# Attention phase: token normalisation, transpose and hi/lo split rescheduled into the value projection

A Trainium2 kernel in raw Bass, reviewed for correctness before it was run.

## The reference

~~~python
import numpy as np
import jax
import jax.numpy as jnp
def _softmax(x, axis=-1):
    return jax.nn.softmax(x, axis=axis)
def _gelu(x):
    return jax.nn.gelu(x, approximate=True)
def _silu(x):
    return jax.nn.silu(x)
def _sigmoid(x):
    return jax.nn.sigmoid(x)
def _layernorm(x, axis=-1, eps=1e-05):
    m = jnp.mean(x, axis=axis, keepdims=True)
    v = jnp.var(x, axis=axis, keepdims=True)
    return (x - m) / jnp.sqrt(v + eps)
def _scatter_add(tgt, idx, src, axis=0):
    return tgt.at[idx].add(src)
def _segment_sum(src, seg, n):
    return jax.ops.segment_sum(src, seg, n)
kernel_name = 'mk_xattn_ffn_d1_seqx_r4_12dc73'
def setup_inputs(seed: int=0):
    np.random.seed(seed)
    _w = jnp.asarray
    def _rec_inputs():
        import jax
        import jax.numpy as jnp
        _rk = jax.random.key(seed)
        x = 7.22e-05 + 1 * jax.random.normal(jax.random.fold_in(_rk, 1), (32, 128, 256), jnp.float32)
        _lenS = 128 - jax.random.randint(jax.random.fold_in(_rk, 7), (32,), 0, max(1, 128 // 4) + 1, jnp.int32)
        _lenS2 = 128 - jax.random.randint(jax.random.fold_in(_rk, 8), (32,), 0, max(1, 128 // 4) + 1, jnp.int32)
        _ctx_768P = jax.random.normal(jax.random.fold_in(_rk, 11), (32, 16, 192), jnp.float32)
        _ctx_768c = jax.random.dirichlet(jax.random.fold_in(_rk, 511), 0.3 * jnp.ones((16,), jnp.float32), (32, 128))
        _ctx_768t = jnp.einsum('bsk,bkd->bsd', _ctx_768c, _ctx_768P)
        _ctx_768t = _ctx_768t * jax.lax.rsqrt(jnp.mean(jnp.square(_ctx_768t)) + 1e-12) * 0.953939
        ctx_768 = 2.09791e-05 + 1.00001 * (_ctx_768t + 0.3 * jax.random.normal(jax.random.fold_in(_rk, 611), (32, 128, 192), jnp.float32))
        return (x, ctx_768)
    x, ctx_768 = _rec_inputs()
    def _L0_xattn_setup():
        import jax, jax.numpy as jnp
        import numpy as np
        HEADS = 16
        DIM_HEAD = 64
        key = jax.random.key(seed)
        ks = jax.random.split(key, 7)
        B, Nq, Dq = (4, 512, 256)
        Nk, Dc = (256, 192)
        inner = HEADS * DIM_HEAD
        sq = 1.0 / np.sqrt(Dq)
        sc = 1.0 / np.sqrt(Dc)
        si = 1.0 / np.sqrt(inner)
        return {'x': jax.random.normal(ks[0], (B, Nq, Dq), dtype=jnp.float32), 'context': jax.random.normal(ks[1], (B, Nk, Dc), dtype=jnp.float32), 'Wq': jax.random.normal(ks[2], (Dq, inner), dtype=jnp.float32) * sq, 'Wk': jax.random.normal(ks[3], (Dc, inner), dtype=jnp.float32) * sc, 'Wv': jax.random.normal(ks[4], (Dc, inner), dtype=jnp.float32) * sc, 'Wo': jax.random.normal(ks[5], (inner, Dq), dtype=jnp.float32) * si, 'bo': jax.random.normal(ks[6], (Dq,), dtype=jnp.float32) * 0.01}
    _L0_xattn_all = _L0_xattn_setup()
    _L0_xattn_in = {k: v for k, v in _L0_xattn_all.items() if k in ('Wq', 'Wk', 'Wv', 'Wo', 'bo')}
    del _L0_xattn_all
    def _L0_ffn_setup():
        import jax, jax.numpy as jnp
        import numpy as np
        D = 256
        H = 1024
        E = 8
        B = 2
        T = 512
        LN_EPS = 1e-05
        def _layer_norm(r, gamma, beta):
            mu = jnp.mean(r, axis=-1, keepdims=True)
            var = jnp.mean(jnp.square(r - mu), axis=-1, keepdims=True)
            return (r - mu) * jax.lax.rsqrt(var + LN_EPS) * gamma + beta
        key = jax.random.key(seed)
        ks = jax.random.split(key, 9)
        s_in = 1.0 / np.sqrt(D)
        s_hid = 1.0 / np.sqrt(H)
        x = jax.random.normal(ks[0], (B, T, D), dtype=jnp.float32)
        Wg = jax.random.uniform(ks[1], (D, E), jnp.float32, -s_in, s_in)
        bg = jax.random.uniform(ks[2], (E,), jnp.float32, -s_in, s_in)
        W1 = jax.random.uniform(ks[3], (E, D, H), jnp.float32, -s_in, s_in)
        b1 = jax.random.uniform(ks[4], (E, H), jnp.float32, -s_in, s_in)
        W2 = jax.random.uniform(ks[5], (E, H, D), jnp.float32, -s_hid, s_hid)
        b2 = jax.random.uniform(ks[6], (E, D), jnp.float32, -s_hid, s_hid)
        gamma = jnp.ones((D,), jnp.float32)
        beta = jnp.zeros((D,), jnp.float32)
        return {'x': x, 'Wg': Wg, 'bg': bg, 'W1': W1, 'b1': b1, 'W2': W2, 'b2': b2, 'gamma': gamma, 'beta': beta}
    _L0_ffn_all = _L0_ffn_setup()
    _L0_ffn_in = {k: v for k, v in _L0_ffn_all.items() if k in ('Wg', 'bg', 'W1', 'b1', 'W2', 'b2', 'gamma', 'beta')}
    del _L0_ffn_all
    return {'x': x, 'ctx_768': ctx_768, 'L0_xattn_Wq': _L0_xattn_in['Wq'], 'L0_xattn_Wk': _L0_xattn_in['Wk'], 'L0_xattn_Wv': _L0_xattn_in['Wv'], 'L0_xattn_Wo': _L0_xattn_in['Wo'], 'L0_xattn_bo': _L0_xattn_in['bo'], 'L0_ffn_Wg': _L0_ffn_in['Wg'], 'L0_ffn_bg': _L0_ffn_in['bg'], 'L0_ffn_W1': _L0_ffn_in['W1'], 'L0_ffn_b1': _L0_ffn_in['b1'], 'L0_ffn_W2': _L0_ffn_in['W2'], 'L0_ffn_b2': _L0_ffn_in['b2'], 'L0_ffn_gamma': _L0_ffn_in['gamma'], 'L0_ffn_beta': _L0_ffn_in['beta']}
def reference(x, ctx_768, L0_xattn_Wq, L0_xattn_Wk, L0_xattn_Wv, L0_xattn_Wo, L0_xattn_bo, L0_ffn_Wg, L0_ffn_bg, L0_ffn_W1, L0_ffn_b1, L0_ffn_W2, L0_ffn_b2, L0_ffn_gamma, L0_ffn_beta):
    import jax
    import jax.numpy as jnp
    def _L0_xattn_ref(x, context, Wq, Wk, Wv, Wo, bo):
        import jax, jax.numpy as jnp
        import numpy as np
        HEADS = 16
        DIM_HEAD = 64
        B, Nq, _ = x.shape
        Nk = context.shape[1]
        h, dh = (HEADS, DIM_HEAD)
        q = (x @ Wq).reshape(B, Nq, h, dh)
        k = (context @ Wk).reshape(B, Nk, h, dh)
        v = (context @ Wv).reshape(B, Nk, h, dh)
        scale = 1.0 / jnp.sqrt(jnp.asarray(dh, dtype=x.dtype))
        scores = jnp.einsum('bqhd,bkhd->bhqk', q, k) * scale
        attn = jax.nn.softmax(scores, axis=-1)
        out = jnp.einsum('bhqk,bkhd->bqhd', attn, v).reshape(B, Nq, h * dh)
        return out @ Wo + bo
    def _L0_ffn_ref(x, Wg, bg, W1, b1, W2, b2, gamma, beta):
        import jax, jax.numpy as jnp
        import numpy as np
        D = 256
        H = 1024
        E = 8
        B = 2
        T = 512
        LN_EPS = 1e-05
        def _layer_norm(r, gamma, beta):
            mu = jnp.mean(r, axis=-1, keepdims=True)
            var = jnp.mean(jnp.square(r - mu), axis=-1, keepdims=True)
            return (r - mu) * jax.lax.rsqrt(var + LN_EPS) * gamma + beta
        logits = jnp.einsum('btd,de->bte', x, Wg) + bg
        top2_vals, top2_idx = jax.lax.top_k(logits, 2)
        scores = jax.nn.softmax(top2_vals, axis=-1)
        onehot = jax.nn.one_hot(top2_idx, E, dtype=x.dtype)
        combine = jnp.einsum('btk,btke->bte', scores, onehot)
        h = jnp.einsum('btd,edh->bteh', x, W1) + b1[None, None]
        h = jax.nn.gelu(h, approximate=False)
        y = jnp.einsum('bteh,ehd->bted', h, W2) + b2[None, None]
        out = jnp.einsum('bted,bte->btd', y, combine)
        return _layer_norm(x + out, gamma, beta)
    x = x + _L0_xattn_ref(_layernorm(x, axis=-1), ctx_768, L0_xattn_Wq, L0_xattn_Wk, L0_xattn_Wv, L0_xattn_Wo, L0_xattn_bo)
    x = x + _L0_ffn_ref(_layernorm(x, axis=-1), L0_ffn_Wg, L0_ffn_bg, L0_ffn_W1, L0_ffn_b1, L0_ffn_W2, L0_ffn_b2, L0_ffn_gamma, L0_ffn_beta)
    return x
_drawn_inputs = setup_inputs
def setup_inputs(seed=0):
    import zlib
    import numpy as np
    out = dict(_drawn_inputs(seed))
    spreads = {'L0_ffn_gamma': (1.0, 0.2), 'L0_ffn_beta': (0.0, 0.1)}
    factors = {'L0_xattn_bo': 5.381, 'L0_ffn_bg': 4.153, 'L0_ffn_b1': 8.0, 'L0_ffn_b2': 8.0}
    for name, (base, spread) in spreads.items():
        noise = np.random.default_rng([zlib.crc32(name.encode()), seed]).standard_normal(out[name].shape)
        drawn = base * np.exp(spread * noise) if base else spread * noise
        out[name] = jnp.asarray(drawn.astype(out[name].dtype))
    for name, factor in factors.items():
        out[name] = (out[name] * factor).astype(out[name].dtype)
    return out
~~~

## The kernel before

This version passed the check below.

Parts that the change does not touch are left out, as marked.

~~~python
from contextlib import ExitStack
import concourse.bass as bass
from concourse import mybir
F32 = mybir.dt.float32
F32R = mybir.dt.float32r
BF16 = mybir.dt.bfloat16
I32 = mybir.dt.int32
U32 = mybir.dt.uint32
ALU = mybir.AluOpType
ACT = mybir.ActivationFunctionType
AX_X = mybir.AxisListType.X
P = 128
B, D, DC = 32, 256, 192
HEADS, DH = 16, 64
INNER = HEADS * DH
GB = 4
GT = GB * P
NG = B // GB
NM = INNER // P
KD = D // P
E, H = 8, 1024
KH = H // P
REGION = B * P + P
SLOTS = (2 * B * P + E * (P - 1)) // P + 1
RING = 2
WIDE = KD * H
TILE_BITS = 7
assert KD * H == KH * D and 1 << TILE_BITS == P
EPS = 1e-5
CELLS = 16
RSQRT_SEED = 0x5F3759DF
def pair_bank_order(gate):
    order = [f"v{j}" for j in range(2 * GB)] + ["q0", "k0", "q1", "k1"]
    for m in range(NM):
        if gate and m != RANK_STEP:
            order += ROUTING_STEPS.get(m, [])
        if m >= 2:
            order.append(f"o{m - 2}")
        if gate and m == RANK_STEP:
            order += ROUTING_STEPS[m]
        if m < NM - 2:
            order += [f"q{m + 2}", f"k{m + 2}"]
    return order + [f"o{NM - 2}", f"o{NM - 1}"]
Z_STEP, LOGITS_STEP, RANK_STEP = 2, 3, 5
ROUTING_STEPS = {Z_STEP: ["z0", "z1"], LOGITS_STEP: ["logits"], RANK_STEP: ["rank"]}
EARLY = range(6)
LATE = range(6, NM)
SCATTER_STEPS = {5: [(0, 0), (0, 1)], 6: [(1, 0), (1, 1), (2, 0)], 7: [(2, 1), (3, 0), (3, 1)]}
FIRST, LATER, LAST = pair_bank_order(False), pair_bank_order(True), ["z0", "z1", "logits", "rank"]
assert len(FIRST) % 2 == 0 and len(LATER) % 2 == 0
def pair_bank(name, g):
    if isinstance(g, int) and g == 0:
        at, before = FIRST.index(name), 0
    elif isinstance(g, int) and g == NG:
        at, before = LAST.index(name), len(FIRST) // 2 + (NG - 1) * (len(LATER) // 2)
    else:
        at, before = LATER.index(name), g * (len(LATER) // 2) + (len(FIRST) - len(LATER)) // 2
    return at % 2, before + at // 2
def is_first(g):
    return isinstance(g, int) and g == 0
def build(nc, x, ctx_in, Wq, Wk, Wv, Wo, bo, Wg, bg, W1, b1, W2, b2, gamma, beta, out):
    x2_dram = nc.dram_tensor("x2_dram", (B * P, D), F32).ap()
    z_dram = nc.dram_tensor("z_dram", (B * P, D), F32).ap()
    routed_in = nc.dram_tensor("routed_in", (E * REGION + P, D), F32).ap()
    routed_out = nc.dram_tensor("routed_out", (SLOTS * P, D), F32).ap()
    with ExitStack() as whole:
        def keep(name, shape, dt):
            return whole.enter_context(nc.sbuf_tensor(name, shape, dt))
# ... lines 69 to 87 left out
def rsqrt_and_shift(nc, link, mv, t, rstd, shift):
    v, a = t[:, 0:GB], t[:, GB:2 * GB]
    link(nc.vector.tensor_scalar(v, mv[:, :, 1], EPS, None, ALU.add))
    link(nc.vector.tensor_scalar(a.bitcast(I32), v.bitcast(I32), 1, None, ALU.logical_shift_right))
    link(nc.vector.tensor_scalar(rstd.bitcast(I32), a.bitcast(I32), -1.0, float(RSQRT_SEED),
                                 ALU.mult, ALU.add))
# ... lines 94 to 101 left out
def attention(nc, x, ctx_in, Wq, Wk, Wv, Wo, bo, Wg, bg, x2_dram, z_dram, routed_in,
              ident, places_all, weights_all, chosen_sum, ones_b, cells):
    with ExitStack() as ctx:
        def sb(name, shape, dt=F32):
            return ctx.enter_context(nc.sbuf_tensor(name, shape, dt))
        def psum(name, shape):
            return ctx.enter_context(nc.psum_tensor(name, shape, F32))
        def sem(name):
            return ctx.enter_context(nc.semaphore(name))
# ... lines 111 to 177 left out
        def filled(eng, name, g):
            b, n = pair_bank(name, g)
            eng.wait_ge(full[b], n + 1)
            return b
        def drained(eng, name, g, taken=None):
            b, n = pair_bank(name, g)
            if b != taken:
                eng.wait_ge(free[b], n + 1)
        @block.sync
        def _(sp):
# ... lines 188 to 205 left out
            sp.wait_ge(x2_ready, GB * NG)
            last = (NG - 1) * GT
            sp.dma_start(x2_dram[last:last + GT, :].rearrange("(b p) d -> p b d", p=P), x2[:, :, :]).then_inc(x2_stored, 16)
            sp.wait_ge(z_ready, NG)
            sp.dma_start(z_dram[last:last + GT, :].rearrange("(b p) d -> p b d", p=P), z[:, :, :]).then_inc(z_stored, 16)
            sp.wait_ge(x2_stored, 16 * NG)
            sp.wait_ge(z_stored, 16 * NG)
        @block.gpsimd
        def _(pool):
# ... lines 215 to 230 left out
            def group(g):
# ... lines 232 to 235 left out
                for b in range(GB):
                    last = pool.tensor_scalar(xn[:, b, :], xin[:, b, :], rstd1[:, b:b + 1], shift1[:, b:b + 1], ALU.mult, ALU.add)
                last.then_inc(xn_ready, 1)
            def residual(g):
                if not is_first(g):
# ... lines 241 to 243 left out
            def normalise_out(g):
# ... lines 245 to 249 left out
                for b in range(GB):
                    last = pool.tensor_scalar(z[:, b, :], x2[:, b, :], rstd2[:, b:b + 1], shift2[:, b:b + 1], ALU.mult, ALU.add)
                last.then_inc(z_ready, 1)
            def scatter(g, picks):
                if picks[0] == (0, 0):
                    pool.wait_ge(places_ready, g)
                    carry(pool, cells[:, 2, :])
                for b, k in picks:
                    pool.indirect_dma_start(
                        out=routed_in, out_offset=bass.IndirectOffsetOnAxis(ap=places[:, b, k:k + 1], axis=0),
                        in_=z[:, b, :], in_offset=None).then_inc(scattered, 16)
            def steps(g, ms):
                for m in ms:
                    for a in range(2):
                        pool.wait_ge(rec_ready, g * (2 * NM) + 2 * m + a + 1)
                        pool.tensor_tensor(probs[:, m % 2, a, :, :], probs[:, m % 2, a, :, :],
                                           row_rec[:, a, :].unsqueeze(2).to_broadcast([P, GB, P]), ALU.mult).then_inc(p_ready, 1)
                    if m in SCATTER_STEPS and not is_first(g):
                        scatter(g, SCATTER_STEPS[m])
            def turn(g):
                group(g)
                steps(g - 1 if isinstance(g, int) else pool.snap(g - 1), LATE)
                normalise_out(g)
                residual(g)
                steps(g, EARLY)
            group(0)
            residual(0)
            steps(0, EARLY)
            turn(1)
            with pool.Fori(2, NG) as g:
                turn(g)
            steps(NG - 1, LATE)
            normalise_out(NG)
            scatter(NG, [(b, k) for b in range(GB) for k in range(2)])
            pool.wait_ge(scattered, 16 * 2 * GB * NG)
        @block.scalar
        def _(act):
            def halves(n):
                return stage[:, n % 2, 0:INNER], stage[:, n % 2, INNER:2 * INNER]
            act.dma_start(stage[:, 0, 0:INNER], Wv[0:P, :]).then_inc(w_in[0], 16)
            act.dma_start(stage[0:DH, 0, INNER:], Wv[P:DC, :]).then_inc(w_in[0], 16)
            act.dma_start(stage[DH:P, 0, INNER:], Wv[P:DC, :]).then_inc(w_in[0], 16)
# ... lines 292 to 296 left out
            act.dma_start(wg[:, :, :], Wg.rearrange("(k p) e -> p k e", p=P)).then_inc(small_in, 16)
            for n, (hi, end) in enumerate(((wv_hi, wv_end), (wk_hi, wk_end))):
                act.wait_ge(w_in[n], 48)
                nc.scalar.activation(hi[:, :], halves(n)[0], ACT.Copy).then_inc(w_hi, 1)
                nc.scalar.activation(end[:, :], halves(n)[1], ACT.Copy).then_inc(w_hi, 1)
            act.wait_ge(w_ready, 1)
            act.dma_start(stage[:, 0, :].rearrange("p (k n) -> p k n", k=KD), Wq.rearrange("(k p) n -> p k n", p=P)).then_inc(w_in[2], 16)
            act.wait_ge(w_ready, 2)
            act.dma_start(stage[:, 1, :].rearrange("p (k n) -> p k n", k=NM), Wo.rearrange("(k p) n -> p k n", p=P)).then_inc(w_in[3], 16)
            act.wait_ge(w_in[2], 16)
            nc.scalar.activation(wq_hi[:, :, :].rearrange("p k n -> p (k n)"), stage[:, 0, :], ACT.Copy).then_inc(w_hi, 1)
            act.wait_ge(w_in[3], 16)
            nc.scalar.activation(wo_hi[:, :, :].rearrange("p k n -> p (k n)"), stage[:, 1, :], ACT.Copy).then_inc(w_hi, 1)
            def queries_keys(g, m):
                if not (is_first(g) and m < 2):
                    act.wait_ge(s_full, g * NM + m - 1)
                b = filled(act, f"q{m}", g)
                nc.scalar.activation(qT[:, m % 2, :], pair[:, b, :], ACT.Copy, scale=DH ** -0.5).then_inc(free[b], 1)
                b = filled(act, f"k{m}", g)
                nc.scalar.activation(kT[:, m % 2, :], pair[:, b, :], ACT.Copy).then_inc(free[b], 1)
            def group(g):
                for j in range(2 * GB):
                    b = filled(act, f"v{j}", g)
                    nc.scalar.activation(v[:, j // 2, 512 * (j % 2):512 * (j % 2) + 512], pair[:, b, :], ACT.Copy).then_inc(free[b], 1)
                queries_keys(g, 0)
                queries_keys(g, 1)
            def inputs_hi(g):
                for k, hi in enumerate((cT_hi, cT_end_hi)):
                    act.wait_ge(c_full, 2 * g + k + 1)
                    nc.scalar.activation(hi[:, :], t_flat[:, k, :], ACT.Copy).then_inc(cT_hi_ready, 1)
                for k in range(KD):
                    act.wait_ge(x_full, KD * g + k + 1)
                    nc.scalar.activation(xT_hi[:, k, :], t_flat[:, k, :], ACT.Copy).then_inc(xT_hi_ready, 1)
            def steps(g, ms):
                gate = not is_first(g)
                for m in ms:
                    if gate and m == Z_STEP:
                        routed_tokens_out(g)
                    if m >= 2:
                        outputs_hi(g, m - 2)
                    exponentials(g, m, 0)
                    if m >= 1:
                        probs_out(g, m - 1)
                    exponentials(g, m, 1)
                    if m < NM - 2:
                        queries_keys(g, m + 2)
                    if gate and m == LOGITS_STEP + 1:
                        routing_odds(g)
            def exponentials(g, m, a):
                act.wait_ge(shifted, g * (2 * NM) + 2 * m + a + 1)
                nc.scalar.activation(probs[:, m % 2, a, :, :], probs[:, m % 2, a, :, :], ACT.Exp).then_inc(expd, 1)
            def end(g):
                outputs_hi(g, NM - 2)
                probs_out(g, NM - 1)
# ... lines 351 to 368 left out
            group(0)
            steps(0, EARLY)
            with act.Fori(1, NG) as g:
                last = act.snap(g - 1)
                steps(last, LATE)
                end(last)
                inputs_hi(g)
                group(g)
                steps(g, EARLY)
            steps(NG - 1, LATE)
            end(NG - 1)
            routed_tokens_out(NG)
            routing_odds(NG)
        @block.vector
        def _(dve):
            for n, (lo, hi, end) in enumerate(((wv_lo, wv_hi, wv_end), (wk_lo, wk_hi, wk_end))):
                dve.wait_ge(w_hi, 2 * n + 2)
                nc.vector.tensor_tensor(lo[:, :], stage[:, n, 0:INNER], hi[:, :].bitcast(F32), ALU.subtract)
                nc.vector.tensor_tensor(end[DH:P, :], stage[DH:P, n, INNER:], end[DH:P, :].bitcast(F32), ALU.subtract).then_inc(w_ready, 1)
            def late_weights():
                dve.wait_ge(w_hi, 5)
# ... lines 390 to 394 left out
            def statistics(link, src):
# ... lines 396 to 401 left out
                link(i)
            def norm1(g, link):
                dve.wait_ge(x_in, g * 16 + 16)
                if not is_first(g):
                    dve.wait_ge(xn_ready, g)
                statistics(link, xin)
                rsqrt_and_shift(nc, link, mv, tmp, rstd1[:, :], shift1[:, :]).then_inc(norm1_ready, 1)
            def norm2(g, link):
                dve.wait_ge(x2_ready, GB * g)
                if not (isinstance(g, int) and g == 1):
                    dve.wait_ge(z_ready, g - 1)
                statistics(link, x2)
                rsqrt_and_shift(nc, link, mv, tmp, rstd2[:, :], shift2[:, :]).then_inc(norm2_ready, 1)
            def outputs_lo(g, m):
                b = pair_bank(f"o{m}", g)[0]
                dve.wait_ge(oT_hi_ready, g * NM + m + 1)
                i = nc.vector.tensor_tensor(oT_lo[:, m, :], pair[:, b, :], oT_hi[:, m, :].bitcast(F32), ALU.subtract)
                i.then_inc(free[b], 1)
            def inputs_lo(g):
                for k, (lo, hi, rows) in enumerate(((cT_lo, cT_hi, P), (cT_end_lo, cT_end_hi, DH))):
                    dve.wait_ge(cT_hi_ready, 2 * g + k + 1)
                    nc.vector.tensor_tensor(lo[0:rows, :], t_flat[0:rows, k, :], hi[0:rows, :].bitcast(F32), ALU.subtract).then_inc(cT_ready, 1)
                for k in range(KD):
                    dve.wait_ge(xT_hi_ready, KD * g + k + 1)
                    nc.vector.tensor_tensor(xT_lo[:, k, :], t_flat[:, k, :], xT_hi[:, k, :].bitcast(F32), ALU.subtract).then_inc(xT_ready, 1)
            def steps(g, link, ms):
                gate = not is_first(g)
                for m in ms:
                    n = g * (2 * NM) + 2 * m
                    if gate and m == LOGITS_STEP:
                        routing_in(g, m)
                    dve.wait_ge(s_full, g * NM + m + 1)
                    if not (is_first(g) and m < 2):
                        dve.wait_ge(t_full, n - 2)
                    for a in range(2):
                        link(nc.vector.tensor_reduce(row_max[:, a, :], s_ps[:, m % 2, a, :, :], AX_X, ALU.max))
                        nc.vector.tensor_tensor(probs[:, m % 2, a, :, :], s_ps[:, m % 2, a, :, :],
                                                row_max[:, a, :].unsqueeze(2).to_broadcast([P, GB, P]), ALU.subtract).then_inc(shifted, 1)
                        if a == 0 and m >= 2:
                            outputs_lo(g, m - 2)
                    if gate and m == RANK_STEP:
                        routing_in(g, m)
                    for a in range(2):
# ... lines 445 to 449 left out
                    if gate:
                        routing(g, m, link)
            def end(g):
                outputs_lo(g, NM - 2)
                outputs_lo(g, NM - 1)
# ... lines 455 to 468 left out
            def routing(g, m, link):
# ... lines 470 to 484 left out
                    for t in range(1, GB):
                        link(nc.vector.tensor_tensor(sums[:, t, :], sums[:, t - 1, :], chosen[:, t - 1, :], ALU.add))
                    i = nc.vector.tensor_tensor(chosen_sum[:, :], sums[:, GB - 1, :], chosen[:, GB - 1, :], ALU.add)
                    i.then_inc(chosen_ready, 1)
                if m == RANK_STEP:
                    drained(dve, "rank", g)
                    link(nc.vector.tensor_tensor(place2[:, :, :, :], picks[:, :, :, :],
                                                 place[:, :, :].unsqueeze(2).to_broadcast([P, GB, 2, E]), ALU.mult))
                    link(nc.vector.tensor_reduce(place_f[:, :, :], place2[:, :, :, :], AX_X, ALU.add))
                    if not (isinstance(g, int) and g == 1):
                        dve.wait_ge(scattered, (16 * 2 * GB) * g - 16 * 2 * GB)
                    i = nc.vector.tensor_copy(places[:, :, :], place_f[:, :, :])
                    i.then_inc(places_ready, 1)
                    nc.vector.tensor_copy(places_all[:, bass.ds(g - 1, 1), :, :].rearrange("p g t k -> p (g t) k"), place_f[:, :, :])
                    dve.wait_ge(odds_ready, g)
                    link(nc.vector.tensor_scalar(gap[:, :], odds[:, :], 1.0, None, ALU.add))
                    link(nc.vector.reciprocal(p_best[:, :, 0], gap[:, :]))
                    link(nc.vector.tensor_tensor(p_best[:, :, 1], p_best[:, :, 0], odds[:, :], ALU.mult))
                    link(nc.vector.tensor_copy(weights_all[:, bass.ds(g - 1, 1), :, :].rearrange("p g t k -> p (g t) k"), p_best[:, :, :]))
            def turn(g, last, link):
                norm1(g, link)
                steps(last, link, LATE)
                end(last)
                inputs_lo(g)
                tokens_out(last)
                norm2(g, link)
                steps(g, link, EARLY)
            link = Links(dve, chain)
            dve.wait_ge(const_ready, 7)
            norm1(0, link)
            inputs_lo(0)
            late_weights()
            steps(0, link, EARLY)
            turn(1, 0, link)
            first_links = link.n
            with dve.Fori(2, NG) as g:
                link = Links(dve, chain, g * LINKS_PER_GROUP + (first_links - 2 * LINKS_PER_GROUP))
                turn(g, dve.snap(g - 1), link)
                assert link.n == LINKS_PER_GROUP, link.n
            link = Links(dve, chain, first_links + (NG - 2) * LINKS_PER_GROUP)
            steps(NG - 1, link, LATE)
            end(NG - 1)
            tokens_out(NG - 1)
            norm2(NG, link)
            for m in (LOGITS_STEP, RANK_STEP):
                routing_in(NG, m)
                routing(NG, m, link)
        @block.tensor
        def _(pe):
            mm, tr = nc.tensor.matmul, nc.tensor.transpose
            def three(out, a_hi, a_lo, b_hi, b_lo, start, stop):
                mm(out, a_hi, b_hi, start=start, stop=False)
# ... lines 537 to 582 left out
            def project_out(g, t, ms):
                rows = slice(t * P, t * P + P)
                if 0 in ms:
                    pe.wait_ge(shifted, g * (2 * NM) + (2 * NM - 2 if t < 2 else 2 * NM))
                for m in ms:
                    if t == 0 and m >= NM - 4:
                        drained(pe, f"o{m}", g)
                    i = three(y_ps[:, t, 0:D], oT_hi[:, m, rows], oT_lo[:, m, rows], wo_hi[:, m, :], wo_lo[:, m, :],
                              m == 0, m == NM - 1)
                if NM - 1 in ms:
                    i.then_inc(y_full, 1)
            def transpose_context(g):
                pe.wait_ge(c_in, g * 32 + 32)
                for k in range(2):
                    for t in range(GB):
                        i = tr(t_ps[:, k, t, :], cin[:, t, k * P:k * P + P], ident[:, :])
                    i.then_inc(c_full, 1)
            def transpose_tokens(g):
                pe.wait_ge(xn_ready, g + 1)
                for k in range(KD):
                    pe.wait_ge(cT_ready, 2 * g + k + 1)
                    for t in range(GB):
                        i = tr(t_ps[:, k, t, :], xn[:, t, k * P:k * P + P], ident[:, :])
                    i.then_inc(x_full, 1)
            def group(g):
                for j in range(2 * GB):
                    b = take(pe, f"v{j}", g)
                    t, cols = slice(j // 2 * P, j // 2 * P + P), slice(j % 2 * 512, j % 2 * 512 + 512)
                    three(pair[:, b, :], cT_hi[:, t], cT_lo[:, t], wv_hi[:, cols], wv_lo[:, cols], True, False)
                    mm(pair[:, b, :], cT_end_hi[:, t], wv_end[:, cols], start=False, stop=False)
                    mm(pair[:, b, :], cT_end_lo[0:DH, t], wv_end[0:DH, cols], start=False, stop=True).then_inc(full[b], 1)
                if is_first(g):
                    pe.wait_ge(w_ready, 3)
                project_queries_keys(g, 0)
                drained(pe, f"v{2 * GB - 2}", g)
                drained(pe, f"v{2 * GB - 1}", g)
                project_queries_keys(g, 1)
            def steps(g, ms):
                for m in ms:
                    gate = not is_first(g) and m in EARLY
                    if gate and m != RANK_STEP:
                        routing(g, m)
                    scores(g, m)
                    if m >= 2:
                        weigh_values(g, m - 2)
                    if 1 <= m < NM - 1:
                        transpose_probs(g, m - 1)
                    if gate and m == RANK_STEP:
                        routing(g, m)
                    if m < NM - 2:
                        project_queries_keys(g, m + 2)
            def end(g, between=lambda part: None):
                most = range(NM - 3)
                project_out(g, 0, most)
                project_out(g, 1, most)
                transpose_probs(g, NM - 2)
                project_out(g, 2, most)
                weigh_values(g, NM - 2)
                project_out(g, 3, most)
                for t in range(2):
                    project_out(g, t, [NM - 3])
                transpose_probs(g, NM - 1)
                for t in range(2, GB):
                    project_out(g, t, [NM - 3])
                weigh_values(g, NM - 1)
                between(0)
                for t in range(GB):
                    project_out(g, t, [NM - 2])
                between(1)
                for t in range(GB):
                    project_out(g, t, [NM - 1])
            def routing(g, m):
                if m == Z_STEP:
                    pe.wait_ge(z_ready, g)
                    for k in range(KD):
                        b = take(pe, f"z{k}", g)
                        for t in range(GB):
                            i = tr(pair[:, b, t * P:t * P + P], z[:, t, k * P:k * P + P], ident[:, :])
                        i.then_inc(full[b], 1)
                if m == LOGITS_STEP:
                    b = take(pe, "logits", g)
                    drained(pe, "z0", g, b)
                    drained(pe, "z1", g, b)
                    for t in range(GB):
                        for k in range(KD):
                            i = mm(pair[:, b, t * E:t * E + E], zT[:, k, t * P:t * P + P], wg[:, k, :], start=(k == 0), stop=(k == KD - 1))
                    i.then_inc(full[b], 1)
                if m == RANK_STEP:
                    pe.wait_ge(chosen_ready, g)
                    b = take(pe, "rank", g)
                    for t in range(GB):
                        mm(pair[:, b, t * E:t * E + E], before[:, :], chosen[:, t, :], start=True, stop=False)
                        i = mm(pair[:, b, t * E:t * E + E], ones_b[:, :], sums[:, t, :], start=False, stop=True)
                    i.then_inc(full[b], 1)
            pe.wait_ge(const_ready, 7)
            pe.wait_ge(small_in, 48)
            transpose_context(0)
            pe.wait_ge(w_ready, 2)
            transpose_tokens(0)
            group(0)
            steps(0, EARLY)
            pe.wait_ge(w_ready, 4)
            with pe.Fori(1, NG) as g:
                last = pe.snap(g - 1)
                steps(last, LATE)
                end(last, lambda part: (transpose_context, transpose_tokens)[part](g))
                group(g)
                steps(g, EARLY)
            steps(NG - 1, LATE)
            end(NG - 1)
            routing(NG, Z_STEP)
            routing(NG, LOGITS_STEP)
            routing(NG, RANK_STEP)
LINKS_PER_GROUP = 75
def experts(nc, W1, b1, W2, b2, routed_in, routed_out, ident, places_all, chosen_sum, ones_b, cells):
    with ExitStack() as ctx:
        def sb(name, shape, dt=F32):
            return ctx.enter_context(nc.sbuf_tensor(name, shape, dt))
        def psum(name, shape):
            return ctx.enter_context(nc.psum_tensor(name, shape, F32))
        def sem(name):
            return ctx.enter_context(nc.semaphore(name))
        w1_hi, w1_lo = sb("w1_hi", [P, RING * WIDE], F32R), sb("w1_lo", [P, RING * WIDE], F32R)
        w2_hi, w2_lo = sb("w2_hi", [P, RING * WIDE], F32R), sb("w2_lo", [P, RING * WIDE], F32R)
        w1_stage, w2_stage = sb("w1_stage", [P, WIDE]), sb("w2_stage", [P, WIDE])
        w1_first, w2_first = sb("w1_first", [P, WIDE]), sb("w2_first", [P, WIDE])
# ... lines 709 to 748 left out
        def _(sp):
# ... lines 750 to 766 left out
            def store(s, j):
                row = s * P if isinstance(s, int) else sp.snap(s * P)
                sp.wait_ge(y_ready, s + 2)
                sp.dma_start(routed_out[bass.ds(row, P), :], y[:, j, :]).then_inc(y_stored[j], 16)
# ... lines 771 to 782 left out
        def _(pool):
# ... lines 784 to 812 left out
            def weights(e, r, more):
                done = from_table(pool, end_slot, pool.snap(e - RING) if not isinstance(e, int) else e - RING, SLOTS + 1, 1)
                pool.wait_ge(y_ready, done)
                carry(pool, cells[:, 7, :])
# ... lines 817 to 820 left out
            def after(e):
                pool.wait_ge(weights_ready, e + 1)
                load_weights(e + 1 if isinstance(e, int) else pool.snap(e + 1))
            split(1, 1)
            after(1)
# ... lines 826 to 858 left out
        def _(dve):
# ... lines 860 to 863 left out
            nc.vector.tensor_tensor(pad_row[:, :], counts[:, :], regions[:, :], ALU.add).then_inc(pads_ready, 1)
            link(nc.vector.tensor_scalar(tiles_i[:, :], counts[:, :], float(P - 1), None, ALU.add))
            link(nc.vector.tensor_scalar(tiles_i[:, :], tiles_i[:, :], TILE_BITS, None, ALU.logical_shift_right))
            link(nc.vector.tensor_copy(tiles[:, :], tiles_i[:, :]))
            link(nc.vector.tensor_copy(ends[:, 0:1], tiles[:, 0:1]))
            for e in range(1, E):
                link(nc.vector.tensor_tensor(ends[:, e:e + 1], ends[:, e - 1:e], tiles[:, e:e + 1], ALU.add))
            nc.vector.tensor_scalar(end_slot[:, :], ends[:, :], 1.0, None, ALU.add).then_inc(y_ready, 1)
            link(nc.vector.tensor_tensor(passed[:, :, :], slot_no[:, :].unsqueeze(2).to_broadcast([P, SLOTS, E]),
                                         ends[:, :].unsqueeze(1).to_broadcast([P, SLOTS, E]), ALU.is_ge))
# ... lines 874 to 877 left out
            link(nc.vector.tensor_tensor(tile_no[:, :], slot_no[:, :], tile_no[:, :], ALU.subtract))
            link(nc.vector.tensor_scalar(tile_no[:, :], tile_no[:, :], float(P), None, ALU.mult))
            link(nc.vector.scalar_tensor_tensor(out=slot_row[:, :], in0=slot_expert[:, :], scalar=float(REGION),
                                                in1=tile_no[:, :], op0=ALU.mult, op1=ALU.add))
            nc.vector.tensor_scalar(x_row[:, :], slot_row[:, :], float(E * REGION), None, ALU.min)
            link(nc.vector.tensor_scalar(owner[:, :], slot_expert[:, :], float(E - 1), None, ALU.min))
            nc.vector.tensor_scalar(need[:, :], owner[:, :], 1.0, None, ALU.add)
            link(nc.vector.tensor_scalar(half[:, :], owner[:, :], RING - 1, None, ALU.bitwise_and))
            nc.vector.tensor_scalar(w_at[:, :], half[:, :], float(WIDE), None, ALU.mult)
            nc.vector.tensor_scalar(b1_at[:, :], half[:, :], float(H), None, ALU.mult)
            nc.vector.tensor_scalar(b2_at[:, :], half[:, :], float(D), None, ALU.mult).then_inc(slots_ready, 1)
            for n, (lo, hi, stage) in enumerate(((w1_lo, w1_hi, w1_first), (w2_lo, w2_hi, w2_first))):
                dve.wait_ge(first_hi, n + 1)
# ... lines 891 to 907 left out
            def outputs(s, j):
                at = from_table(dve, b2_at, s, (RING - 1) * D)
                if not (isinstance(s, int) and s < 2):
                    dve.wait_ge(y_stored[j], (s // 2) * 16 if isinstance(s, int) else s * 8 - 8 * j)
                dve.wait_ge(yo_full, s + 1)
                nc.vector.tensor_tensor(y[:, j, :], yo_ps[:, 0:D], b2_all[:, bass.ds(at, D)], ALU.add).then_inc(y_ready, 1)
            def step(s, j, more=True):
                bias_hidden(s)
                if more:
                    low_inputs(s + 1 if isinstance(s, int) else dve.snap(s + 1))
                if not (isinstance(s, int) and s == 0):
                    outputs(s - 1 if isinstance(s, int) else dve.snap(s - 1), 1 - j)
                low_hidden(s)
            def places_out():
# ... lines 922 to 945 left out
        def _(pe):
# ... lines 947 to 952 left out
            def transpose_inputs(s, j):
                pe.wait_ge(tile_in[j], (s // 2 + 1) * 16 if isinstance(s, int) else s * 8 + (16 - 8 * j))
                for k in range(KD):
                    i = tr(rt_ps[:, k, :], tile[:, j, k * P:k * P + P], ident[:, :])
# ... lines 957 to 989 left out
            def step(s, j):
                fixed = isinstance(s, int)
                after = s + 1 if fixed else pe.snap(s + 1)
                last = s - 1 if fixed else pe.snap(s - 1)
                hidden_at = hidden_registers(after)
                transpose_inputs(after, 1 - j)
                if not (fixed and s == 0):
                    outputs(last, output_registers(last))
                transpose_hidden(s)
                hidden(after, *hidden_at)
# ... lines 1000 to 1003 left out
            with pe.Fori(0, SLOTS // 2 - 1) as i:
                step(pe.snap(i * 2 + 1), 1)
                step(pe.snap(i * 2 + 2), 0)
            last = SLOTS - 1
            outputs(last - 1, output_registers(last - 1))
            transpose_hidden(last)
            outputs(last, output_registers(last))
def combine(nc, x2_dram, z_dram, routed_out, gamma, beta, places_all, weights_all, cells, out):
    with ExitStack() as ctx:
        def sb(name, shape, dt=F32):
            return ctx.enter_context(nc.sbuf_tensor(name, shape, dt))
        def sem(name):
            return ctx.enter_context(nc.semaphore(name))
# ... lines 1017 to 1033 left out
        def _(sp):
            sp.dma_start(gamma_all[:, :], gamma.rearrange("(a n) -> a n", a=1).to_broadcast([P, D])).then_inc(params_in, 16)
            sp.dma_start(beta_all[:, :], beta.rearrange("(a n) -> a n", a=1).to_broadcast([P, D])).then_inc(params_in, 16)
            def load(g, j):
                row = g * GT if isinstance(g, int) else sp.snap(g * GT)
                if not isinstance(g, int):
                    sp.wait_ge(result_ready, g - 1)
                sp.dma_start(z[:, j, :, :], z_dram[bass.ds(row, GT), :].rearrange("(b p) d -> p b d", p=P)).then_inc(z_in[j], 16)
                sp.dma_start(x2[:, j, :, :], x2_dram[bass.ds(row, GT), :].rearrange("(b p) d -> p b d", p=P)).then_inc(x2_in[j], 16)
            def store(g, j):
                at = g * GB if isinstance(g, int) else sp.snap(g * GB)
                sp.wait_ge(result_ready, g + 1)
                sp.dma_start(out[bass.ds(at, GB), :, :].rearrange("b p d -> p b d"), result[:, j, :, :]).then_inc(out_stored[j], 16)
# ... lines 1047 to 1059 left out
        def _(pool):
            def gather(g, j):
# ... lines 1062 to 1065 left out
                for b in range(GB):
                    for k in range(2):
                        pool.indirect_dma_start(
                            out=y[:, j, b, k, :], out_offset=None, in_=routed_out,
                            in_offset=bass.IndirectOffsetOnAxis(ap=rows[:, j, b, k:k + 1], axis=0)).then_inc(y_in[j], 16)
            def add_beta(g, j):
                pool.wait_ge(params_in, 32)
                pool.wait_ge(x2_in[j], (g // 2 + 1) * 16 if isinstance(g, int) else g * 8 + (16 - 8 * j))
                pool.tensor_tensor(x2[:, j, :, :], x2[:, j, :, :], beta_all[:, :].unsqueeze(1).to_broadcast([P, GB, D]), ALU.add).then_inc(x2_beta_ready, 1)
            gather(0, 0)
# ... lines 1076 to 1098 left out
        def _(dve):
            def take_rows(g, j):
                at = g if isinstance(g, int) else dve.snap(g)
                nc.vector.tensor_copy(rows[:, j, :, :], places_all[:, bass.ds(at, 1), :, :].rearrange("p g t k -> p (g t) k")).then_inc(rows_ready, 1)
            def add_up(g, j, link):
                fixed = isinstance(g, int)
                if not (fixed and g < 2):
                    dve.wait_ge(normed_ready, g - 1)
                dve.wait_ge(z_in[j], (g // 2 + 1) * 16 if fixed else g * 8 + (16 - 8 * j))
                dve.wait_ge(y_in[j], (g // 2 + 1) * (32 * GB) if fixed else g * (16 * GB) + (32 - 16 * j) * GB)
                for k in range(2):
                    for b in range(GB):
                        w = weights_all[:, bass.ds(g, 1), b:b + 1, k:k + 1].rearrange("p g t k -> p (g t k)")
                        i = nc.vector.scalar_tensor_tensor(out=r[:, j, b, :], in0=y[:, j, b, k, :], scalar=w,
                                                           in1=(z if k == 0 else r)[:, j, b, :], op0=ALU.mult, op1=ALU.add)
                    link(i)
                for b in range(GB):
# ... lines 1116 to 1131 left out
            def step(g, j, link, ahead=True):
# ... lines 1133 to 1135 left out
                if not (isinstance(g, int) and g == 0):
                    finish(g - 1 if isinstance(g, int) else dve.snap(g - 1), 1 - j, link)
                scale(g, j, link)
            take_rows(0, 0)
# ... lines 1140 to 1155 left out
STEP_LINKS = 16
_INS = ["x", "ctx_768", "L0_xattn_Wq", "L0_xattn_Wk", "L0_xattn_Wv", "L0_xattn_Wo", "L0_xattn_bo", "L0_ffn_Wg",
        "L0_ffn_bg", "L0_ffn_W1", "L0_ffn_b1", "L0_ffn_W2", "L0_ffn_b2", "L0_ffn_gamma", "L0_ffn_beta"]
def kernel(**inputs):
# ... lines 1160 to 1164 left out
    for name in _INS:
        a = _np.ascontiguousarray(inputs[name])
        arrays[f"in_{name}"] = a
        args.append(nc.dram_tensor(f"in_{name}", a.shape, mybir.dt.from_np(a.dtype), kind="ExternalInput").ap())
    args.append(nc.dram_tensor("out_0", (B, P, D), F32, kind="ExternalOutput").ap())
# ... lines 1170 to 1173 left out
~~~

## The change

The change takes the token path of a group (norm1, `xn`, transpose, hi/lo split) off the boundary between two groups. The tensor engine starts the value projection from the context alone and transposes the tokens just before value block `X_AT = 5`. The scalar and vector engines split their input preparation into a context half and a token half to match. Pool and vector finish the late steps of the previous group before they normalise the next one.

~~~diff
--- before.py
+++ after.py
@@ -44,8 +44,9 @@
 Z_STEP, LOGITS_STEP, RANK_STEP = 2, 3, 5
 ROUTING_STEPS = {Z_STEP: ["z0", "z1"], LOGITS_STEP: ["logits"], RANK_STEP: ["rank"]}
 EARLY = range(6)
 LATE = range(6, NM)
+X_AT = 5
 SCATTER_STEPS = {5: [(0, 0), (0, 1)], 6: [(1, 0), (1, 1), (2, 0)], 7: [(2, 1), (3, 0), (3, 1)]}
 FIRST, LATER, LAST = pair_bank_order(False), pair_bank_order(True), ["z0", "z1", "logits", "rank"]
 assert len(FIRST) % 2 == 0 and len(LATER) % 2 == 0
 def pair_bank(name, g):
@@ -266,10 +267,10 @@
                                            row_rec[:, a, :].unsqueeze(2).to_broadcast([P, GB, P]), ALU.mult).then_inc(p_ready, 1)
                     if m in SCATTER_STEPS and not is_first(g):
                         scatter(g, SCATTER_STEPS[m])
             def turn(g):
+                steps(g - 1 if isinstance(g, int) else pool.snap(g - 1), LATE)
                 group(g)
-                steps(g - 1 if isinstance(g, int) else pool.snap(g - 1), LATE)
                 normalise_out(g)
                 residual(g)
                 steps(g, EARLY)
             group(0)
@@ -315,16 +316,19 @@
                 b = filled(act, f"k{m}", g)
                 nc.scalar.activation(kT[:, m % 2, :], pair[:, b, :], ACT.Copy).then_inc(free[b], 1)
             def group(g):
                 for j in range(2 * GB):
+                    if j == X_AT:
+                        tokens_hi(g)
                     b = filled(act, f"v{j}", g)
                     nc.scalar.activation(v[:, j // 2, 512 * (j % 2):512 * (j % 2) + 512], pair[:, b, :], ACT.Copy).then_inc(free[b], 1)
                 queries_keys(g, 0)
                 queries_keys(g, 1)
             def inputs_hi(g):
                 for k, hi in enumerate((cT_hi, cT_end_hi)):
                     act.wait_ge(c_full, 2 * g + k + 1)
                     nc.scalar.activation(hi[:, :], t_flat[:, k, :], ACT.Copy).then_inc(cT_hi_ready, 1)
+            def tokens_hi(g):
                 for k in range(KD):
                     act.wait_ge(x_full, KD * g + k + 1)
                     nc.scalar.activation(xT_hi[:, k, :], t_flat[:, k, :], ACT.Copy).then_inc(xT_hi_ready, 1)
             def steps(g, ms):
@@ -420,8 +424,9 @@
             def inputs_lo(g):
                 for k, (lo, hi, rows) in enumerate(((cT_lo, cT_hi, P), (cT_end_lo, cT_end_hi, DH))):
                     dve.wait_ge(cT_hi_ready, 2 * g + k + 1)
                     nc.vector.tensor_tensor(lo[0:rows, :], t_flat[0:rows, k, :], hi[0:rows, :].bitcast(F32), ALU.subtract).then_inc(cT_ready, 1)
+            def tokens_lo(g):
                 for k in range(KD):
                     dve.wait_ge(xT_hi_ready, KD * g + k + 1)
                     nc.vector.tensor_tensor(xT_lo[:, k, :], t_flat[:, k, :], xT_hi[:, k, :].bitcast(F32), ALU.subtract).then_inc(xT_ready, 1)
             def steps(g, link, ms):
@@ -501,19 +506,21 @@
                     link(nc.vector.reciprocal(p_best[:, :, 0], gap[:, :]))
                     link(nc.vector.tensor_tensor(p_best[:, :, 1], p_best[:, :, 0], odds[:, :], ALU.mult))
                     link(nc.vector.tensor_copy(weights_all[:, bass.ds(g - 1, 1), :, :].rearrange("p g t k -> p (g t) k"), p_best[:, :, :]))
             def turn(g, last, link):
-                norm1(g, link)
                 steps(last, link, LATE)
                 end(last)
                 inputs_lo(g)
+                norm1(g, link)
                 tokens_out(last)
+                tokens_lo(g)
                 norm2(g, link)
                 steps(g, link, EARLY)
             link = Links(dve, chain)
             dve.wait_ge(const_ready, 7)
             norm1(0, link)
             inputs_lo(0)
+            tokens_lo(0)
             late_weights()
             steps(0, link, EARLY)
             turn(1, 0, link)
             first_links = link.n
@@ -605,8 +612,10 @@
                         i = tr(t_ps[:, k, t, :], xn[:, t, k * P:k * P + P], ident[:, :])
                     i.then_inc(x_full, 1)
             def group(g):
                 for j in range(2 * GB):
+                    if j == X_AT:
+                        transpose_tokens(g)
                     b = take(pe, f"v{j}", g)
                     t, cols = slice(j // 2 * P, j // 2 * P + P), slice(j % 2 * 512, j % 2 * 512 + 512)
                     three(pair[:, b, :], cT_hi[:, t], cT_lo[:, t], wv_hi[:, cols], wv_lo[:, cols], True, False)
                     mm(pair[:, b, :], cT_end_hi[:, t], wv_end[:, cols], start=False, stop=False)
@@ -630,9 +639,9 @@
                     if gate and m == RANK_STEP:
                         routing(g, m)
                     if m < NM - 2:
                         project_queries_keys(g, m + 2)
-            def end(g, between=lambda part: None):
+            def end(g, following=None):
                 most = range(NM - 3)
                 project_out(g, 0, most)
                 project_out(g, 1, most)
                 transpose_probs(g, NM - 2)
@@ -644,12 +653,12 @@
                 transpose_probs(g, NM - 1)
                 for t in range(2, GB):
                     project_out(g, t, [NM - 3])
                 weigh_values(g, NM - 1)
-                between(0)
+                if following is not None:
+                    transpose_context(following)
                 for t in range(GB):
                     project_out(g, t, [NM - 2])
-                between(1)
                 for t in range(GB):
                     project_out(g, t, [NM - 1])
             def routing(g, m):
                 if m == Z_STEP:
@@ -677,16 +686,15 @@
             pe.wait_ge(const_ready, 7)
             pe.wait_ge(small_in, 48)
             transpose_context(0)
             pe.wait_ge(w_ready, 2)
-            transpose_tokens(0)
             group(0)
             steps(0, EARLY)
             pe.wait_ge(w_ready, 4)
             with pe.Fori(1, NG) as g:
                 last = pe.snap(g - 1)
                 steps(last, LATE)
-                end(last, lambda part: (transpose_context, transpose_tokens)[part](g))
+                end(last, g)
                 group(g)
                 steps(g, EARLY)
             steps(NG - 1, LATE)
             end(NG - 1)
~~~

## The check

The check is the build for the chip, then a run in the instruction-level simulator with its race detector on. The run must end, and the outputs must be finite and agree with the reference within bounds. The ways it can end:

A. it passes
B. a data race: two accesses to the same memory (SBUF, PSUM or DRAM) that nothing orders, a PSUM bank conflict among them
C. a semaphore race: a wait that different increments can meet, or an increment or clear that is not ordered with a wait and can change what the wait sees
D. deadlock or hang: instructions wait on each other for ever, whether the build finds the cycle, the simulator stops, or the run times out
E. NaN or inf turns up in an output or on the way
F. wrong values: finite, but they differ from the reference by more than the check allows
G. a read of memory that was never written or still holds another tile's data, or an access out of bounds
H. the build refuses the kernel: no space, an operand or instruction that the hardware rules do not allow, or a check of the builder such as low-precision accumulation
I. the chip stops the program with an error

## The review, before the run

**Context operands of the value projection (least trusted).** `cT_hi` and `cT_end_hi` are written by the scalar engine in `inputs_hi`. `cT_lo` and `cT_end_lo` are written by the vector engine in `inputs_lo`, which increments `cT_ready` twice per group. The tensor engine reads all four in `group`, in `three(pair[:, b, :], cT_hi[:, t], cT_lo[:, t], ...)` and the two `cT_end` matmuls.

The only tensor-engine wait on `cT_ready` in the shown code is `pe.wait_ge(cT_ready, 2 * g + k + 1)` inside `transpose_tokens`. Before the change that function ran ahead of `group`. The wait meant for reuse of `t_ps` therefore also covered every read of `cT`. Now it runs at `j == X_AT`, after v0 to v4 have been issued.

What remains in front of v0 is `take(pe, "v0", g)`, whose body is hidden. Its use and the neighbouring `filled` and `drained` suggest that it waits only on `free[b]`.

- Group 0: v0 and v1 are the first users of banks 0 and 1, so no drain is needed. `pe.wait_ge(w_ready, 2)` is met by the vector engine's weight split, which precedes `inputs_lo(0)` in its program. At that moment the scalar engine still has the Wq and Wo transfers and conversions ahead of `inputs_hi(0)`. The tensor engine can read `cT_hi` before its first write.
- Groups 1 to 7: v0 and v1 follow o6 and o7 in the banks. Those are freed by `outputs_lo` in the vector engine's `end(last)`, which precedes `inputs_lo(g)`. `project_out` waits on the same drains. `transpose_context(g)` precedes the reads, but the tensor engine waits for neither the scalar copy nor the vector subtract that follow it.

The Trainium skill, "Trainium Architecture — The Big Picture", says engines run independently and only semaphores order them. Here nothing orders the writes of `cT` against the reads for v0 and v1, nor those of `cT_lo` and `cT_end_lo` against the reads for v2 to v4. The scalar and vector engines wait only for `c_full` and `cT_hi_ready`.

In group 0 the early read would pick up unwritten bytes, which the simulator holds as NaN. A NaN could be what surfaces, but the unordered pair is the direct fault.

**Token operands.** The chain is norm1, `norm1_ready`, `xn_ready`, transposes, `x_full`, `tokens_hi`, `xT_hi_ready`, `tokens_lo`, `xT_ready`. `project_queries_keys` follows all eight v blocks. Its wait on `xT_ready` is hidden and was already needed.

**`t_ps` reuse.** The token transposes still wait per k for `cT_ready`, so both context readers of that half are done.

**Deadlock.** The scalar engine drains v0 to v4 and then waits for `x_full`. The tensor engine issues v0 to v4 and then waits for `xn_ready`. Pool needs norm1, which needs only `inputs_lo(g)`, the loaded `xin` and the previous `xn_ready`. `tokens_out(last)` needs the output projection, which precedes `group(g)`. The tensor engine transposes before `take` of v5. No cycle appears.

**Pool order.** `steps(last, LATE)` before `group(g)` matches the vector order, since norm1 now follows `end(last)`.

**Counts.** Per group `cT_ready` rises by 2, `xT_hi_ready` and `xT_ready` by KD = 2, and `x_full` by 2, as before. norm1 stays inside `turn`, so `link.n` remains 75. `tokens_lo` adds no links. `tokens_lo(0)` is called outside the loop and `tokens_hi(0)` through `group(0)`.

**Scratch.** `mv` and `tmp` are shared by norm1 and norm2 on one engine through the chain. `rstd1` is protected by `dve.wait_ge(xn_ready, g)`.

**Bank order and numerics.** `pair_bank_order` is unchanged because tokens use `t_ps`. The arithmetic is the same.

A repair would put `pe.wait_ge(cT_ready, 2 * g + 2)` at the head of the tensor engine's `group`.

Chances: A 8%, B 64%, C 2%, D 4%, E 13%, F 3%, G 5%, H 1%, I 0%.

Forecast: B

## The result

The version read memory that it had not written, or went out of bounds.

~~~text
RuntimeError: Attempt to read data for sbuf tensor cT_hi (id: 35) accessed memory that's uninitialized
~~~

## The repair

A later version passed the same check. Against the failing version:

~~~diff
--- before.py
+++ after.py
@@ -601,23 +601,23 @@
             def transpose_context(g):
                 pe.wait_ge(c_in, g * 32 + 32)
                 for k in range(2):
                     for t in range(GB):
                         i = tr(t_ps[:, k, t, :], cin[:, t, k * P:k * P + P], ident[:, :])
                     i.then_inc(c_full, 1)
             def transpose_tokens(g):
                 pe.wait_ge(xn_ready, g + 1)
                 for k in range(KD):
-                    pe.wait_ge(cT_ready, 2 * g + k + 1)
                     for t in range(GB):
                         i = tr(t_ps[:, k, t, :], xn[:, t, k * P:k * P + P], ident[:, :])
                     i.then_inc(x_full, 1)
             def group(g):
+                pe.wait_ge(cT_ready, 2 * g + 2)
                 for j in range(2 * GB):
                     if j == X_AT:
                         transpose_tokens(g)
                     b = take(pe, f"v{j}", g)
                     t, cols = slice(j // 2 * P, j // 2 * P + P), slice(j % 2 * 512, j % 2 * 512 + 512)
                     three(pair[:, b, :], cT_hi[:, t], cT_lo[:, t], wv_hi[:, cols], wv_lo[:, cols], True, False)
                     mm(pair[:, b, :], cT_end_hi[:, t], wv_end[:, cols], start=False, stop=False)
                     mm(pair[:, b, :], cT_end_lo[0:DH, t], wv_end[0:DH, cols], start=False, stop=True).then_inc(full[b], 1)
                 if is_first(g):
~~~

## Which parts matter

Each of these was run through the same check:

- only the part of the repair at lines 610 to 610 (from `pe.wait_ge(cT_ready, 2 * g + k + 1)`) of the failing version: read memory that it had not written, or went out of bounds, as before
- only the part of the repair at lines 615 to 615 (from `for j in range(2 * GB):`) of the failing version: passed the check

## Why

The value projection in the tensor engine's `group` reads the context operands with `three(pair[:, b, :], cT_hi[:, t], cT_lo[:, t], wv_hi[:, cols], wv_lo[:, cols], True, False)` and two `cT_end` matmuls. The scalar engine writes the `hi` operands in `inputs_hi`. The vector engine writes `cT_lo` and `cT_end_lo` in `inputs_lo`, which posts `cT_ready` twice per group.

In the shown code the tensor engine meets `cT_ready` in one place only: `pe.wait_ge(cT_ready, 2 * g + k + 1)` in `transpose_tokens`. Before the change `transpose_tokens(0)` ran ahead of `group(0)`, and in the loop it ran inside `end`, ahead of `group(g)`. The wait thus covered two things: reuse of `t_ps` and readiness of the context operands. The change moved the call to `if j == X_AT:` with `X_AT = 5`. Blocks v0 to v4 now read the operands ahead of that wait.

Group 0 gives the message. The tensor engine runs `transpose_context(0)`, passes `pe.wait_ge(w_ready, 2)` and enters `group(0)`. The second `w_ready` comes from the vector engine's split of the Wk weights, which follows the scalar engine's first four copies. That same value releases the scalar engine only to start the Wo transfer. It must still wait for `w_in[2]` and `w_in[3]` and make two more copies.

`inputs_hi` is defined after those lines, so its call for group 0 comes later still. By the message, the copy to `cT_hi` had not landed when it was read, and in the shown code the first unguarded reader is v0. The first matmul in `three` is `mm(out, a_hi, b_hi, start=start, stop=False)`, and its `a_hi` is `cT_hi`, the tensor the tool names. The other shown reader, `inputs_lo`, waits on `cT_hi_ready` first.

The repair puts `pe.wait_ge(cT_ready, 2 * g + 2)` at the head of `group`. That value is reached only after both passes of `inputs_lo`, and each pass waits for the scalar copy of its half. So all four operands are written before v0. Over eight groups the last wait is 2·7+2 = 16, which equals the 16 increments. This part alone passed the check, so it is the cure: it orders the reads behind the writes.

Deleting the wait in `transpose_tokens` cures nothing. Alone it failed as before. Beside the new line the old wait is redundant, because `transpose_tokens` is called from inside `group` after `2 * g + 2` has been met.

Some points are not settled. The message does not name the reading instruction. In groups 1 to 7 the same missing order would let v0 and v1 read the previous group's context, which is written memory. From v2 on, the scalar engine drains v0 only after `inputs_hi(g)`, so if the hidden `take` waits on that drain, only `cT_lo` and `cT_end_lo` stay unordered for v2 to v4. The failing run stopped before any report on that, so what it would show there is not run.

## On a chip

Yes, it could do harm: the Trainium skill's overview page says engines run independently and meet only through semaphores, and no shown semaphore holds the matmuls of v0 and v1 behind the writes of the `cT` tensors, or those of v2 to v4 behind the vector engine's writes of `cT_lo` and `cT_end_lo`. On the code, group 0 could multiply whatever the buffer held, and later groups could use the previous group's context, giving wrong values. How often the chip's timing would lose this order is not shown.

## The review in hindsight

The review named the cause and proposed the very line that cured it, but chose another letter: B at 64%, with G at 5%. The deciding step was sound: the wait in `transpose_tokens` had covered every read of `cT`, and it now runs after v0 to v4.

The choice of letter went wrong at "A NaN could be what surfaces, but the unordered pair is the direct fault." It assumed that the early read would be let through and reported later as a NaN or a race.

The review had already written "The tensor engine can read `cT_hi` before its first write." The startup code makes that order likely. `w_ready` at 2 releases the tensor engine into `group(0)`, while the scalar engine still has the Wo transfer, two waits and two copies before `inputs_hi`. The first access to `cT_hi` is therefore likely a read with no earlier write to pair with. That points to the uninitialised read as the first report, with the race mattering for the later groups.

## What to carry to other kernels

When a call is moved later, list every semaphore wait inside it and every later access that relied on that wait, not only the access beside it. Here a wait that seemed to guard reuse of `t_ps` also guarded the operands of the next matmuls, and a wait at their first consumer restored the order. Trace the first trip separately from the steady trips: the same missing wait can show as a read of unwritten memory at first use, where later trips could read old data.
